# Moving the last stripe's s_j off TensorE: DVE products for all four stripes, one stripe summed on ScalarE, and the set-up order around it

A Trainium2 kernel in raw Bass, reviewed for correctness before it was run.

## The reference

~~~python
import numpy as np
import jax
import jax.numpy as jnp
def _softmax(x, axis=-1):
    return jax.nn.softmax(x, axis=axis)
def _gelu(x):
    return jax.nn.gelu(x, approximate=True)
def _silu(x):
    return jax.nn.silu(x)
def _sigmoid(x):
    return jax.nn.sigmoid(x)
def _layernorm(x, axis=-1, eps=1e-05):
    m = jnp.mean(x, axis=axis, keepdims=True)
    v = jnp.var(x, axis=axis, keepdims=True)
    return (x - m) / jnp.sqrt(v + eps)
def _scatter_add(tgt, idx, src, axis=0):
    return tgt.at[idx].add(src)
def _segment_sum(src, seg, n):
    return jax.ops.segment_sum(src, seg, n)
kernel_name = 'mk_adj_resnorm_d1_adj_r2_415a81'
def setup_inputs(seed: int=0):
    np.random.seed(seed)
    _w = jnp.asarray
    def _rec_inputs():
        import jax
        import jax.numpy as jnp
        _gk = jax.random.key(seed)
        x = 0.0002279 + 0.9999 * jax.random.normal(jax.random.fold_in(_gk, 1), (4096, 128), jnp.float32)
        _a = jax.random.bernoulli(jax.random.fold_in(_gk, 2), 0.00195312, (4096, 4096))
        _a = jnp.logical_or(_a, jnp.swapaxes(_a, -1, -2))
        _a = jnp.logical_or(_a, jnp.eye(4096, dtype=bool))
        adj = _a.astype(jnp.int32)
        return (x, adj)
    x, adj = _rec_inputs()
    def _L0_gnn_setup():
        import jax, jax.numpy as jnp
        import numpy as np
        N, D = (4096, 128)
        key = jax.random.key(seed)
        k1, k2, k3 = jax.random.split(key, 3)
        adj = jax.random.randint(k1, (N, N), 0, 2, dtype=jnp.int32)
        emb = jax.random.normal(k2, (N, D), dtype=jnp.float32)
        attn = jax.random.normal(k3, (2 * D, 1), dtype=jnp.float32)
        return {'adj': adj, 'emb': emb, 'attn': attn}
    _L0_gnn_all = _L0_gnn_setup()
    _L0_gnn_in = {k: v for k, v in _L0_gnn_all.items() if k in ('attn',)}
    del _L0_gnn_all
    return {'x': x, 'adj': adj, 'L0_gnn_attn': _L0_gnn_in['attn']}
def reference(x, adj, L0_gnn_attn):
    import jax
    import jax.numpy as jnp
    def _L0_gnn_ref(adj, emb, attn):
        import jax, jax.numpy as jnp
        import numpy as np
        N, D = (4096, 128)
        d = emb.shape[1]
        s_i = emb @ attn[:d]
        s_j = emb @ attn[d:]
        e = jax.nn.leaky_relu(s_i + s_j.T, negative_slope=0.2)
        neg_inf = jnp.float32(-1000000000.0)
        e = e + jnp.where(adj > 0, jnp.float32(0.0), neg_inf)
        alpha = jax.nn.softmax(e, axis=1)
        return alpha @ emb
    x = _layernorm(x + _L0_gnn_ref(adj, x, L0_gnn_attn), axis=-1)
    return x
_drawn_inputs = setup_inputs
def setup_inputs(seed=0):
    import zlib
    import numpy as np
    out = dict(_drawn_inputs(seed))
    spreads = {}
    factors = {}
    for name, (base, spread) in spreads.items():
        noise = np.random.default_rng([zlib.crc32(name.encode()), seed]).standard_normal(out[name].shape)
        drawn = base * np.exp(spread * noise) if base else spread * noise
        out[name] = jnp.asarray(drawn.astype(out[name].dtype))
    for name, factor in factors.items():
        out[name] = (out[name] * factor).astype(out[name].dtype)
    return out
~~~

## The kernel before

This version passed the check below.

~~~python
import concourse.bass as bass
from concourse import mybir
from contextlib import ExitStack
def gat_kernel(nc: bass.Bass, x: bass.AP, adj: bass.AP, attn: bass.AP, out: bass.AP):
    fp32 = mybir.dt.float32
    i32 = mybir.dt.int32
    u8 = mybir.dt.uint8
    u32 = mybir.dt.uint32
    ALU = mybir.AluOpType
    ACT = mybir.ActivationFunctionType
    X = mybir.AxisListType.X
    P = 128
    N, D = x.shape
    D1 = D + 1
    PITCH = D + 2
    Q = 4
    B = 32
    K = 4
    F = 2
    QC = F * B * K
    STRIPE = Q * QC
    STRIPES = N // STRIPE
    SC = F * K
    CHUNKS = STRIPES * SC
    TILES = N // P
    T = 8
    ROWS = T * P
    BLOCKS = N // ROWS
    H = 2
    UROWS = ROWS // H
    G = UROWS // B
    UNITS = STRIPES * H
    ADJ_SLOTS = 4
    BYTE_SLOTS = 4
    W_SLOTS = 8
    TURN_AT = [4, 7]
    HALVED = 2
    HC = HALVED * SC
    LAST = 5
    GROUP = 2
    SLOPE = 0.2
    EPS = 1e-5
    NEG_INF = -1e9
    LEAST = 1e-37
    MOST = 1e28
    BANK = 512
    RB = N // BANK
    S_J_COL = 2 * P
    S_I_BANK = [4, 5, 6, 0, 1, 2, 3, 7]
    WARM = 14
    adj_v = adj.rearrange("(u g a) (st q c) -> u st q a g c", g=G, a=B, q=Q, c=QC)
    xj_v = x.rearrange("(st q f b k) d -> q st b f (k d)", q=Q, f=F, b=B, k=K)
    xi_v = x.rearrange("(t p) d -> p t d", p=P)
    out_v = out.rearrange("(t p) d -> p t d", p=P)
    with ExitStack() as ctx:
        def sb(name, shape, dt):
            return ctx.enter_context(nc.sbuf_tensor(name, shape, dt))
        def sem(name):
            return ctx.enter_context(nc.semaphore(name))
        adj_in = sb("adj_in", [P, ADJ_SLOTS, G, QC], i32)
        mask_bytes = sb("mask_bytes", [P, BYTE_SLOTS, G, QC], u8)
        mask_t = sb("mask_t", [P, 2, F, ROWS, K], u8)
        weights = sb("weights", [P, W_SLOTS, ROWS], fp32)
        x_raw = sb("x_raw", [P, CHUNKS, D], fp32)
        xj = sb("xj", [P, CHUNKS, PITCH], fp32)
        q_row = sb("q_row", [P, N], fp32)
        prod = sb("prod", [P, CHUNKS, D], fp32)
        unused = sb("unused", [P, T, D], fp32)
        y = sb("y", [P, T, D], fp32)
        attn_i = sb("attn_i", [P, 1], fp32)
        attn_iw = sb("attn_iw", [P, P], fp32)
        attn_j = sb("attn_j", [P, D], fp32)
        ident = sb("ident", [P, P], fp32)
        ones = sb("ones", [P, P], fp32)
        s_j = sb("s_j", [P, CHUNKS], fp32)
        r_j = sb("r_j", [P, CHUNKS], fp32)
        d_j = sb("d_j", [P, CHUNKS], fp32)
        smax = sb("smax", [P, 2], fp32)
        shift = sb("shift", [P, 3], fp32)
        rden = sb("rden", [P, T], fp32)
        total = sb("total", [P, T], fp32)
        neg_mean = sb("neg_mean", [P, T], fp32)
        square_sum = sb("square_sum", [P, T], fp32)
        variance = sb("variance", [P, T], fp32)
        half = sb("half", [P, T], fp32)
        rstd = sb("rstd", [P, T], fp32)
        half_moments = sb("half_moments", [P, T, 6], fp32)
        moments = sb("moments", [P, T, 2], fp32)
        offset = sb("offset", [P, T], fp32)
        sig_bias = sb("sig_bias", [P, 1], fp32)
        worst = sb("worst", [P, T + 2], fp32)
        again = sb("again", [1, 1], i32)
        attn_col = sb("attn_col", [P, 1], fp32)
        attn_row = sb("attn_row", [P, D], fp32)
        s_i = sb("s_i", [P, TILES], fp32)
        neg_max = sb("neg_max", [P, 2], fp32)
        den = sb("den", [P, 2], fp32)
        deviation = sb("deviation", [P, 2], fp32)
        eps = sb("eps", [P, 1], fp32)
        xT_slot = W_SLOTS - N // ROWS
        xT = weights[:, xT_slot:, :].rearrange("p w i -> p (w i)")
        xi = prod
        rows = adj_in[:, :, :, :].rearrange("p s g c -> p s (g c)")
        adj_rows = rows[:, 0, :]
        scores = rows[:, 1, :].bitcast(fp32)
        leaky = rows[:, 2, :].bitcast(fp32)
        turned = rows[:, 3, :].bitcast(fp32)
        s_j_row = q_row
        banks = [ctx.enter_context(nc.psum_tensor(f"bank{i}", [P, BANK], fp32)) for i in range(8)]
        x_loaded = [sem(f"x_loaded{st}") for st in range(STRIPES)]
        attn_j_loaded = sem("attn_j_loaded")
        attn_loaded = sem("attn_loaded")
        first_half_loaded = sem("first_half_loaded")
        adj_loaded = [sem(f"adj_loaded{i}") for i in range(ADJ_SLOTS)]
        xi_loaded = sem("xi_loaded")
        y_free = sem("y_free")
        ident_zeroed = sem("ident_zeroed")
        consts_ready = sem("consts_ready")
        attn_wide = sem("attn_wide")
        xT_in_psum = sem("xT_in_psum")
        xT_ready = sem("xT_ready")
        s_i_in_psum = sem("s_i_in_psum")
        products_ready = sem("products_ready")
        s_j_ready = sem("s_j_ready")
        last_s_j_in_psum = sem("last_s_j_in_psum")
        first_bytes_ready = sem("first_bytes_ready")
        row_max_ready = sem("row_max_ready")
        max_turned = sem("max_turned")
        max_found = sem("max_found")
        max_spread = sem("max_spread")
        shift_ready = sem("shift_ready")
        factors_ready = sem("factors_ready")
        s_i_ready = sem("s_i_ready")
        q_ready = sem("q_ready")
        xj_scaled = sem("xj_scaled")
        bytes_ready = sem("bytes_ready")
        mask_ready = sem("mask_ready")
        weights_ready = sem("weights_ready")
        weights_used = sem("weights_used")
        tile_summed = sem("tile_summed")
        den_ready = sem("den_ready")
        rden_ready = sem("rden_ready")
        y_ready = sem("y_ready")
        total_ready = sem("total_ready")
        mean_ready = sem("mean_ready")
        squares_ready = sem("squares_ready")
        half_moments_ready = sem("half_moments_ready")
        moments_ready = sem("moments_ready")
        variance_ready = sem("variance_ready")
        rstd_ready = sem("rstd_ready")
        offset_ready = sem("offset_ready")
        out_ready = sem("out_ready")
        worst_ready = sem("worst_ready")
        worst_turned = sem("worst_turned")
        worst_found = sem("worst_found")
        again_ready = sem("again_ready")
        attn_again = sem("attn_again")
        wide_again = sem("wide_again")
        x_turned = sem("x_turned")
        x_turned_ready = sem("x_turned_ready")
        s_j_in_psum = sem("s_j_in_psum")
        s_j_row_ready = sem("s_j_row_ready")
        s_i_products = sem("s_i_products")
        adj_rows_free = sem("adj_rows_free")
        adj_rows_loaded = sem("adj_rows_loaded")
        score_step = sem("score_step")
        scores_ready = sem("scores_ready")
        probs_ready = sem("probs_ready")
        probs_turned = sem("probs_turned")
        turned_ready = sem("turned_ready")
        sum_ready = sem("sum_ready")
        row_step = sem("row_step")
        mean_again = sem("mean_again")
        squares_again = sem("squares_again")
        deviation_ready = sem("deviation_ready")
        scale_ready = sem("scale_ready")
        row_out_ready = sem("row_out_ready")
        row_stored = sem("row_stored")
        block = ctx.enter_context(nc.Block())
        @block.sync
        def _(sp):
            for st in range(STRIPES):
                for q in range(Q):
                    sp.dma_start(x_raw[B * q:B * (q + 1), st * SC:(st + 1) * SC, :].rearrange("b (f k) d -> b f (k d)", f=F),
                                 xj_v[q, st, :, :, :]).then_inc(x_loaded[st], 16)
            def load_unit(ib, u):
                for q in range(Q):
                    sp.dma_start(adj_in[B * q:B * (q + 1), u % ADJ_SLOTS, :, :],
                                 adj_v[bass.ds(ib * H + u % H, 1), u // H, q, :, :, :].rearrange("o a g c -> (o a) g c")
                                 ).then_inc(adj_loaded[u % ADJ_SLOTS], 16)
            for g, loaded in ((slice(0, G // 2), first_half_loaded), (slice(G // 2, G), adj_loaded[0])):
                for q in range(Q):
                    sp.dma_start(adj_in[B * q:B * (q + 1), 0, g, :], adj_v[0, 0, q, :, g, :]).then_inc(loaded, 16)
            for u in range(1, ADJ_SLOTS):
                load_unit(0, u)
            for u in range(ADJ_SLOTS, UNITS):
                if u == ADJ_SLOTS:
                    sp.wait_ge(first_bytes_ready, 2)
                else:
                    sp.wait_ge(bytes_ready, u - ADJ_SLOTS)
                load_unit(0, u)
            sp.wait_ge(s_j_ready, STRIPES)
            sp.dma_start(xi[:, 0:T, :], xi_v[:, 0:T, :]).then_inc(y_free, 16)
            def load_block(ib):
                for u in range(UNITS):
                    sp.wait_ge(bytes_ready, ib * UNITS + (u - ADJ_SLOTS))
                    load_unit(ib, u)
            load_block(1)
            sp.dma_start(xi[:, T:, :], xi_v[:, T:, :]).then_inc(xi_loaded, 16)
            with sp.Fori(2, BLOCKS) as ib:
                load_block(ib)
            sp.wait_ge(again_ready, 1)
            with sp.If(sp.value_load(again[0:1, 0:1], min_val=0, max_val=1) > 0):
                sp.dma_start(attn_row[:], attn[0:D, :].rearrange("d o -> o d").broadcast_to([P, D])).then_inc(attn_again, 16)
                with sp.Fori(0, TILES) as t:
                    sp.wait_ge(adj_rows_free, t + 1)
                    sp.dma_start(adj_rows, adj[bass.ds(t * P, P), :]).then_inc(adj_rows_loaded, 16)
        @block.gpsimd
        def _(pool):
            nc.gpsimd.memset(ident[:], 0.0).then_inc(ident_zeroed, 1)
            pool.dma_start(attn_j[:], attn[D:2 * D, :].rearrange("d o -> o d").broadcast_to([P, D])
                           ).then_inc(attn_j_loaded, 16)
            nc.gpsimd.memset(ones[:], 1.0)
            nc.gpsimd.memset(half[:], -0.5)
            nc.gpsimd.memset(sig_bias[:], -100.0)
            nc.gpsimd.memset(eps[:], EPS)
            nc.gpsimd.memset(worst[:], 0.0).then_inc(worst_ready, 1)
            pool.wait_ge(ident_zeroed, 1)
            nc.gpsimd.affine_select(out=ident[:], in_=ident[:], compare_op=ALU.not_equal, fill=1.0, base=0,
                                    pattern=[[-1, P]], channel_multiplier=1).then_inc(consts_ready, 1)
            pool.dma_start(attn_i[:], attn[0:D, :]).then_inc(attn_loaded, 16)
            pool.dma_start(attn_col[:], attn[D:2 * D, :]).then_inc(attn_loaded, 16)
            def statistics(call, t0, n):
                g = slice(t0, t0 + n)
                pool.wait_ge(total_ready, call + 1)
                nc.gpsimd.tensor_scalar(neg_mean[:, g], total[:, g], -1.0 / D, 0.0,
                                        ALU.mult, ALU.add).then_inc(mean_ready, 1)
                pool.wait_ge(squares_ready, call + 1)
                nc.gpsimd.tensor_scalar(variance[:, g], square_sum[:, g], 1.0 / D, EPS,
                                        ALU.mult, ALU.add).then_inc(variance_ready, 1)
                pool.wait_ge(variance_ready, call + 1)
                nc.gpsimd.tensor_tensor(rstd[:, g], variance[:, g], half[:, g], ALU.pow).then_inc(rstd_ready, 1)
                pool.wait_ge(rstd_ready, call + 1)
                nc.gpsimd.tensor_tensor(offset[:, g], neg_mean[:, g], rstd[:, g], ALU.mult).then_inc(offset_ready, 1)
            for ib in range(BLOCKS - 1):
                statistics(ib, 0, T)
            half_n = half[:, 0:GROUP]
            for g in range(T // GROUP):
                v = slice(g * GROUP, (g + 1) * GROUP)
                pool.wait_ge(moments_ready, (g + 1) * GROUP)
                nc.gpsimd.tensor_scalar(variance[:, v], moments[:, v, 1], 1.0, EPS,
                                        ALU.mult, ALU.add)
                nc.gpsimd.tensor_scalar(neg_mean[:, v], moments[:, v, 0], -1.0, 0.0,
                                        ALU.mult, ALU.add).then_inc(variance_ready, 1)
                pool.wait_ge(variance_ready, BLOCKS + g)
                nc.gpsimd.tensor_tensor(rstd[:, v], variance[:, v], half_n, ALU.pow).then_inc(rstd_ready, 1)
                pool.wait_ge(rstd_ready, BLOCKS + g)
                nc.gpsimd.tensor_tensor(offset[:, v], neg_mean[:, v], rstd[:, v], ALU.mult).then_inc(offset_ready, 1)
        @block.scalar
        def _(act):
            for m in range(CHUNKS // K):
                act.wait_ge(xT_in_psum, m + 1)
                nc.scalar.copy(xT[:, m * BANK:(m + 1) * BANK], banks[m % 4][:, :]).then_inc(xT_ready, 1)
            act.wait_ge(shift_ready, 1)
            nc.scalar.activation(d_j[:], s_j[:], ACT.Exp, bias=shift[:, 1:2], scale=SLOPE).then_inc(factors_ready, 1)
            nc.scalar.activation(r_j[:], s_j[:], ACT.Exp, bias=shift[:, 0:1], scale=1 - SLOPE)
            nc.scalar.activation(xj[:, :, D], s_j[:], ACT.Exp, bias=shift[:, 1:2], scale=SLOPE)
            q_row_v = q_row[:, :].rearrange("p (st q f b k) -> p st f k q b", q=Q, f=F, b=B, k=K)
            def s_i_piece(rb):
                act.wait_ge(s_i_in_psum, rb + 1)
                nc.scalar.activation(q_row_v[:, rb // F, rb % F, :, :, :],
                                     banks[S_I_BANK[rb]][:, :].rearrange("p (k q b) -> p k q b", k=K, q=Q),
                                     ACT.Relu, bias=shift[:, 2:3]).then_inc(s_i_ready, 1)
            def q_factors(first, last):
                nc.scalar.activation(q_row[:, first:last], q_row[:, first:last], ACT.Exp,
                                     scale=SLOPE - 1).then_inc(q_ready, 1)
            for rb in range(ROWS // BANK):
                s_i_piece(rb)
            act.wait_ge(s_i_ready, ROWS // BANK)
            q_factors(0, UROWS)
            for rb in range(3, 7):
                s_i_piece(rb)
            q_factors(UROWS, ROWS)
            def to_bytes(ib, st, first=False):
                for h in range(H):
                    u = st * H + h
                    if first and u == 0:
                        continue
                    if first and u == 2:
                        s_i_piece(2)
                        s_i_piece(7)
                    act.wait_ge(adj_loaded[u % ADJ_SLOTS], 16 * Q * (ib * (UNITS // ADJ_SLOTS) + u // ADJ_SLOTS + 1))
                    if not first:
                        act.wait_ge(mask_ready, ib * UNITS + (u - BYTE_SLOTS + 1))
                    nc.scalar.activation(mask_bytes[:, u % BYTE_SLOTS, :, :], adj_in[:, u % ADJ_SLOTS, :, :],
                                         ACT.Sigmoid, bias=sig_bias[:], scale=200.0).then_inc(bytes_ready, 1)
            def sum_rows(call, ib, t0, n):
                act.wait_ge(y_ready, ib * T + (t0 + n))
                for t in range(t0, t0 + n):
                    last = nc.scalar.activation(unused[:, t, :], y[:, t, :], ACT.Identity, accum_out=total[:, t:t + 1])
                last.then_inc(total_ready, 1)
            def sum_squares(call, t0, n):
                act.wait_ge(mean_ready, call + 1)
                for t in range(t0, t0 + n):
                    last = nc.scalar.activation(unused[:, t, :], y[:, t, :], ACT.Square, bias=neg_mean[:, t:t + 1],
                                                accum_out=square_sum[:, t:t + 1])
                last.then_inc(squares_ready, 1)
            def normalise(call, ib, t0, n):
                act.wait_ge(offset_ready, call + 1)
                for t in range(t0, t0 + n):
                    last = nc.scalar.activation(y[:, t, :], y[:, t, :], ACT.Identity, bias=offset[:, t:t + 1],
                                                scale=rstd[:, t:t + 1])
                last.then_inc(out_ready, 1)
                act.wait_ge(out_ready, call + 1)
                act.wait_ge(xi_loaded, 16)
                act.dma_start(out_v[:, bass.ds(ib * T + t0, n), :], y[:, t0:t0 + n, :]).then_inc(y_free, 16)
            to_bytes(0, 0, first=True)
            to_bytes(0, 1, first=True)
            to_bytes(0, 2)
            act.wait_ge(s_i_ready, RB)
            q_factors(ROWS, N)
            to_bytes(0, 3)
            with act.Fori(1, BLOCKS) as ib:
                to_bytes(ib, 0)
                to_bytes(ib, 1)
                sum_rows(ib - 1, ib - 1, 0, T)
                to_bytes(ib, 2)
                sum_squares(ib - 1, 0, T)
                to_bytes(ib, 3)
                normalise(ib - 1, ib - 1, 0, T)
            ib = BLOCKS - 1
            for g in range(T // GROUP):
                normalise(ib + g, ib, g * GROUP, GROUP)
            act.wait_ge(y_free, 16 * (1 + ib + T // GROUP))
            act.wait_ge(again_ready, 1)
            with act.If(act.value_load(again[0:1, 0:1], min_val=0, max_val=1) > 0):
                for m in range(TILES // 4):
                    act.wait_ge(x_turned, m + 1)
                    nc.scalar.copy(turned[:, m * BANK:(m + 1) * BANK], banks[m % 4][:, :]).then_inc(x_turned_ready, 1)
                for rb in range(RB):
                    act.wait_ge(s_j_in_psum, rb + 1)
                    nc.scalar.copy(s_j_row[:, rb * BANK:(rb + 1) * BANK], banks[rb][:, :]).then_inc(s_j_row_ready, 1)
                with act.Fori(0, TILES) as t:
                    act.wait_ge(scores_ready, t + 1)
                    nc.scalar.activation(scores, scores, ACT.Exp, bias=neg_max[:, 1:2],
                                         accum_out=den[:, 0:1]).then_inc(probs_ready, 1)
                    for m in range(CHUNKS // 4):
                        act.wait_ge(probs_turned, t * (CHUNKS // 4) + (m + 1))
                        nc.scalar.copy(turned[:, m * BANK:(m + 1) * BANK], banks[m % 4][:, :]).then_inc(turned_ready, 1)
                    act.wait_ge(mean_again, t + 1)
                    nc.scalar.activation(unused[:, 0, :], y[:, 0, :], ACT.Square, bias=neg_mean[:, 0:1],
                                         accum_out=square_sum[:, 0:1]).then_inc(squares_again, 1)
                    act.wait_ge(squares_again, t + 1)
                    nc.scalar.activation(deviation[:, 0:1], square_sum[:, 0:1], ACT.Sqrt, bias=eps[:],
                                         scale=1.0 / D).then_inc(deviation_ready, 1)
                    act.wait_ge(scale_ready, t + 1)
                    nc.scalar.activation(y[:, 1, :], y[:, 0, :], ACT.Identity, bias=offset[:, 0:1],
                                         scale=deviation[:, 1:2]).then_inc(row_out_ready, 1)
                    act.wait_ge(row_out_ready, t + 1)
                    act.dma_start(out[bass.ds(t * P, P), :], y[:, 1, :]).then_inc(row_stored, 16)
                    act.wait_ge(row_stored, 16 * t + 16)
        @block.vector
        def _(dve):
            dve.wait_ge(attn_j_loaded, 16)
            for st in range(STRIPES):
                if st < STRIPES - 1:
                    dve.wait_ge(x_loaded[st], 16 * Q)
                    c = slice(st * SC, (st + 1) * SC)
                    nc.vector.tensor_tensor(prod[:, c, :], x_raw[:, c, :], attn_j[:].unsqueeze(1).broadcast_to([P, SC, D]),
                                            ALU.mult).then_inc(products_ready, 1)
                if st == 0:
                    dve.wait_ge(attn_loaded, 32)
                    dve.wait_ge(consts_ready, 1)
                    nc.vector.tensor_scalar(attn_iw[:], ones[:], attn_i[:], None, ALU.mult).then_inc(attn_wide, 1)
                else:
                    c = slice((st - 1) * SC, st * SC)
                    dve.wait_ge(products_ready, st)
                    nc.vector.reduce_sum(s_j[:, c], prod[:, c, :], X).then_inc(s_j_ready, 1)
            def first_bytes(half):
                g = slice(half * G // 2, (half + 1) * G // 2)
                dve.wait_ge(adj_loaded[0] if half else first_half_loaded, 16 * Q)
                nc.vector.tensor_scalar(mask_bytes[:, 0, g, :], adj_in[:, 0, g, :], 0.0, None,
                                        ALU.is_gt).then_inc(first_bytes_ready, 1)
            dve.wait_ge(last_s_j_in_psum, 1)
            nc.vector.tensor_copy(s_j[:, CHUNKS - SC:CHUNKS], banks[7][:, S_J_COL:S_J_COL + SC]).then_inc(s_j_ready, 1)
            dve.wait_ge(s_j_ready, STRIPES)
            nc.vector.reduce_max(smax[:, 0:1], s_j[:], X).then_inc(row_max_ready, 1)
            first_bytes(0)
            dve.wait_ge(max_turned, 1)
            nc.vector.reduce_max(smax[0:1, 1:2], banks[7][0:1, 0:P], X).then_inc(max_found, 1)
            dve.wait_ge(max_spread, 1)
            nc.vector.tensor_scalar(shift[:, 0:1], banks[7][:, P:P + 1], SLOPE - 1, None, ALU.mult)
            nc.vector.tensor_scalar(shift[:, 1:2], banks[7][:, P:P + 1], -SLOPE, None, ALU.mult)
            nc.vector.tensor_copy(shift[:, 2:3], banks[7][:, P:P + 1]).then_inc(shift_ready, 1)
            def scale_xj(st):
                c = slice(st * SC, (st + 1) * SC)
                nc.vector.tensor_tensor(xj[:, c, 0:D], x_raw[:, c, :], d_j[:, c].unsqueeze(2).broadcast_to([P, SC, D]),
                                        ALU.mult).then_inc(xj_scaled, 1)
            def turn_unit(ib, st, h, first=False):
                u = st * H + h
                if first:
                    dve.wait_ge(first_bytes_ready, 2)
                else:
                    dve.wait_ge(bytes_ready, ib * UNITS + u)
                src = mask_bytes[:, u % BYTE_SLOTS, :, :].bitcast(u32).rearrange("p g (f w) -> p g f w", w=B)
                dst = mask_t[:, st % 2, :, :, :].rearrange("p f i k -> p f (i k)").bitcast(u32)
                nc.vector.transpose(dst[:, :, h * UROWS:(h + 1) * UROWS].rearrange("p f (g a) -> p g f a", a=B),
                                    src).then_inc(mask_ready, 1)
            def residual(ib, final=False):
                dve.wait_ge(y_free, 16 * ib + 16)
                for t in range(T):
                    if t < T - 1:
                        dve.wait_ge(tile_summed, ib * (T - 1) + (t + 1))
                    else:
                        dve.wait_ge(weights_used, ib * CHUNKS + CHUNKS)
                    nc.vector.tensor_scalar(rden[:, t:t + 1], banks[t][:, D:D1], LEAST, None, ALU.max).then_inc(den_ready, 1)
                    dve.wait_ge(den_ready, ib * T + (t + 1))
                    nc.vector.reciprocal(rden[:, t:t + 1], rden[:, t:t + 1]).then_inc(rden_ready, 1)
                    dve.wait_ge(rden_ready, ib * T + (t + 1))
                    nc.vector.scalar_tensor_tensor(y[:, t, :], banks[t][:, 0:D], rden[:, t:t + 1],
                                                   xi[:, bass.ds(ib * T + t, 1), :].rearrange("p o d -> p (o d)"),
                                                   ALU.mult, ALU.add).then_inc(y_ready, 1)
                    if final:
                        dve.wait_ge(y_ready, ib * T + (t + 1))
                        nc.vector.bn_stats(half_moments[:, t, :], y[:, t, :]).then_inc(half_moments_ready, 1)
                        dve.wait_ge(half_moments_ready, t + 1)
                        nc.vector.bn_aggr(moments[:, t, :], half_moments[:, t, :]).then_inc(moments_ready, 1)
                dve.wait_ge(worst_ready, ib + 1)
                nc.vector.tensor_tensor(worst[:, 0:T], worst[:, 0:T], rden[:], ALU.max).then_inc(worst_ready, 1)
            def weigh(ib, c, rows, first=False):
                if not first or c >= W_SLOTS:
                    dve.wait_ge(weights_used, ib * CHUNKS + (c - W_SLOTS + 1))
                nc.vector.scalar_tensor_tensor(
                    weights[:, c % W_SLOTS, rows], q_row[:, bass.ds(ib * ROWS + rows.start, rows.stop - rows.start)],
                    r_j[:, c:c + 1], mask_t[:, c // SC % 2, c % SC // K, rows, c % K],
                    ALU.max, ALU.mult).then_inc(weights_ready, 1)
            def stripe(ib, st, first=False, final=False):
                dve.wait_ge(mask_ready, ib * UNITS + (st + 1) * H)
                for s in range(SC):
                    c = st * SC + s
                    weigh(ib, c, slice(0, ROWS), first)
                    if s in TURN_AT and not (final and st == STRIPES - 1):
                        dve.wait_ge(weights_ready, ib * CHUNKS + (st * SC + HC))
                        if st + 1 < STRIPES:
                            turn_unit(ib, st + 1, TURN_AT.index(s))
                        else:
                            turn_unit(ib + 1, 0, TURN_AT.index(s))
                    if first and s == 2 and st + 1 < STRIPES:
                        scale_xj(st + 1)
                    if not first and c == W_SLOTS - LAST - 1:
                        residual(ib - 1)
            for st in range(HALVED):
                for h in range(H):
                    if st == 0:
                        if h == 0:
                            dve.wait_ge(factors_ready, 1)
                            scale_xj(0)
                            first_bytes(1)
                        turn_unit(0, 0, h, first=h == 0)
                        dve.wait_ge(q_ready, h + 1)
                    dve.wait_ge(mask_ready, st * H + h + 1)
                    for s in range(SC):
                        if st == 0 and h == 0 and s == xT_slot:
                            dve.wait_ge(s_i_in_psum, RB)
                        weigh(0, st * SC + s, slice(h * UROWS, (h + 1) * UROWS), first=True)
                        if h == 0 and s == SC // 2:
                            scale_xj(st + 1)
                        if h == 1 and s in TURN_AT:
                            if st >= 1:
                                dve.wait_ge(weights_ready, 2 * st * SC)
                            turn_unit(0, st + 1, TURN_AT.index(s))
            for st in range(HALVED, STRIPES):
                stripe(0, st, first=True)
            dve.wait_ge(q_ready, H + 1)
            with dve.Fori(1, BLOCKS - 1) as ib:
                for st in range(STRIPES):
                    stripe(ib, st)
            for st in range(STRIPES):
                stripe(BLOCKS - 1, st, final=True)
            residual(BLOCKS - 1, final=True)
            dve.wait_ge(worst_ready, BLOCKS + 1)
            nc.vector.reduce_max(worst[:, T:T + 1], worst[:, 0:T], X).then_inc(worst_found, 1)
            dve.wait_ge(worst_turned, 1)
            nc.vector.reduce_max(worst[0:1, T + 1:T + 2], banks[0][0:1, 0:P], X).then_inc(worst_found, 1)
            dve.wait_ge(worst_found, 2)
            nc.vector.tensor_scalar(again[:], worst[0:1, T + 1:T + 2], MOST, None, ALU.is_gt).then_inc(again_ready, 1)
            dve.wait_ge(again_ready, 1)
            with dve.If(dve.value_load(again[0:1, 0:1], min_val=0, max_val=1) > 0):
                dve.wait_ge(attn_again, 16)
                nc.vector.tensor_scalar(attn_iw[:], ones[:], attn_col[:], None, ALU.mult).then_inc(wide_again, 1)
                nc.vector.tensor_tensor(leaky.rearrange("p (t d) -> p t d", t=TILES), xi[:],
                                        attn_row[:].unsqueeze(1).broadcast_to([P, TILES, D]),
                                        ALU.mult).then_inc(s_i_products, 1)
                dve.wait_ge(s_i_products, 1)
                nc.vector.reduce_sum(s_i[:], leaky.rearrange("p (t d) -> p t d", t=TILES), X).then_inc(adj_rows_free, 1)
                dve.wait_ge(adj_rows_free, 1)
                dve.wait_ge(s_j_row_ready, RB)
                with dve.Fori(0, TILES) as t:
                    nc.vector.tensor_scalar(scores, s_j_row[:], s_i[:, bass.ds(t, 1)], None, ALU.add).then_inc(score_step, 1)
                    dve.wait_ge(score_step, t * 4 + 1)
                    nc.vector.scalar_tensor_tensor(leaky, scores, SLOPE, scores, ALU.mult, ALU.max).then_inc(score_step, 1)
                    dve.wait_ge(score_step, t * 4 + 2)
                    dve.wait_ge(adj_rows_loaded, 16 * t + 16)
                    nc.vector.tensor_scalar(scores, adj_rows, 0.0, NEG_INF, ALU.is_le, ALU.mult).then_inc(adj_rows_free, 1)
                    dve.wait_ge(adj_rows_free, t + 2)
                    nc.vector.tensor_tensor(scores, scores, leaky, ALU.add).then_inc(score_step, 1)
                    dve.wait_ge(score_step, t * 4 + 3)
                    nc.vector.reduce_max(neg_max[:, 0:1], scores, X).then_inc(score_step, 1)
                    dve.wait_ge(score_step, t * 4 + 4)
                    nc.vector.tensor_scalar(neg_max[:, 1:2], neg_max[:, 0:1], -1.0, None, ALU.mult).then_inc(scores_ready, 1)
                    dve.wait_ge(sum_ready, t + 1)
                    nc.vector.reciprocal(den[:, 1:2], den[:, 0:1]).then_inc(row_step, 1)
                    dve.wait_ge(row_step, t * 4 + 1)
                    nc.vector.scalar_tensor_tensor(y[:, 0, :], banks[4][:, 0:D], den[:, 1:2],
                                                   xi[:, bass.ds(t, 1), :].rearrange("p o d -> p (o d)"),
                                                   ALU.mult, ALU.add).then_inc(row_step, 1)
                    dve.wait_ge(row_step, t * 4 + 2)
                    nc.vector.reduce_sum(total[:, 0:1], y[:, 0, :], X).then_inc(row_step, 1)
                    dve.wait_ge(row_step, t * 4 + 3)
                    nc.vector.tensor_scalar(neg_mean[:, 0:1], total[:, 0:1], -1.0 / D, None, ALU.mult).then_inc(mean_again, 1)
                    dve.wait_ge(deviation_ready, t + 1)
                    nc.vector.reciprocal(deviation[:, 1:2], deviation[:, 0:1]).then_inc(row_step, 1)
                    dve.wait_ge(row_step, t * 4 + 4)
                    nc.vector.tensor_tensor(offset[:, 0:1], neg_mean[:, 0:1], deviation[:, 1:2],
                                            ALU.mult).then_inc(scale_ready, 1)
                    dve.wait_ge(row_stored, 16 * t + 16)
        @block.tensor
        def _(pe):
            pe.wait_ge(consts_ready, 1)
            for _ in range(WARM):
                nc.tensor.transpose(banks[7][:, 0:P], ident[:], ident[:])
            def turn_x(m):
                if m % F == 0:
                    pe.wait_ge(x_loaded[m // F], 16 * Q)
                if m >= 4:
                    pe.wait_ge(xT_ready, m - 3)
                for k in range(K):
                    last = nc.tensor.transpose(banks[m % 4][:, k * P:(k + 1) * P], x_raw[:, m * K + k, :], ident[:])
                last.then_inc(xT_in_psum, 1)
            def s_i_piece(rb):
                pe.wait_ge(attn_wide, 1)
                pe.wait_ge(xT_ready, rb + 1)
                nc.tensor.matmul(banks[S_I_BANK[rb]][:, :], attn_iw[:], xT[:, rb * BANK:(rb + 1) * BANK],
                                 start=True, stop=True).then_inc(s_i_in_psum, 1)
            for m in range(CHUNKS // K):
                turn_x(m)
                if m in (2, 4, 5):
                    s_i_piece((2, 4, 5).index(m))
            pe.wait_ge(xT_ready, CHUNKS // K)
            for s in range(SC):
                c = CHUNKS - SC + s
                last = nc.tensor.matmul(banks[7][:, S_J_COL + s:S_J_COL + s + 1], xT[:, c * P:(c + 1) * P],
                                        attn_col[:], start=True, stop=True)
            last.then_inc(last_s_j_in_psum, 1)
            s_i_piece(3)
            pe.wait_ge(row_max_ready, 1)
            nc.tensor.transpose(banks[7][0:1, 0:P], smax[:, 0:1], ident[:]).then_inc(max_turned, 1)
            s_i_piece(4)
            pe.wait_ge(max_found, 1)
            nc.tensor.matmul(banks[7][:, P:P + 1], ones[0:1, :], smax[0:1, 1:2], start=True, stop=True).then_inc(max_spread, 1)
            s_i_piece(5)
            s_i_piece(6)
            pe.wait_ge(shift_ready, 1)
            s_i_piece(7)
            def product(c, t):
                return nc.tensor.matmul(banks[t][:, 0:D1], weights[:, c % W_SLOTS, t * P:(t + 1) * P],
                                        xj[:, c, 0:D1], start=(c == 0), stop=(c == CHUNKS - 1))
            def row_block(ib, first=False):
                for c in range(HC if first else 0, CHUNKS - LAST):
                    if first and c % SC == 0:
                        pe.wait_ge(xj_scaled, c // SC + 1)
                    pe.wait_ge(weights_ready, ib * CHUNKS + (HC + c + 1))
                    for t in range(T):
                        if c == 0:
                            pe.wait_ge(y_ready, (ib - 1) * T + (t + 1))
                        last = product(c, t)
                    last.then_inc(weights_used, 1)
                for t in range(T):
                    for c in range(CHUNKS - LAST, CHUNKS):
                        if t == 0:
                            pe.wait_ge(weights_ready, ib * CHUNKS + (HC + c + 1))
                        last = product(c, t)
                        if t == T - 1:
                            last.then_inc(weights_used, 1)
                    if t < T - 1:
                        last.then_inc(tile_summed, 1)
            for st in range(HALVED):
                pe.wait_ge(xj_scaled, st + 1)
                for h in range(H):
                    if st == 0:
                        pe.wait_ge(s_i_ready, RB if h else RB - 2)
                    for s in range(SC):
                        pe.wait_ge(weights_ready, (st * H + h) * SC + s + 1)
                        for t in range(h * T // H, (h + 1) * T // H):
                            last = product(st * SC + s, t)
                        if h == H - 1:
                            last.then_inc(weights_used, 1)
            row_block(0, first=True)
            with pe.Fori(1, BLOCKS) as ib:
                row_block(ib)
            pe.wait_ge(worst_found, 1)
            nc.tensor.transpose(banks[0][0:1, 0:P], worst[:, T:T + 1], ident[:]).then_inc(worst_turned, 1)
            pe.wait_ge(again_ready, 1)
            with pe.If(pe.value_load(again[0:1, 0:1], min_val=0, max_val=1) > 0):
                for m in range(TILES // 4):
                    if m >= 4:
                        pe.wait_ge(x_turned_ready, m - 3)
                    for k in range(4):
                        last = nc.tensor.transpose(banks[m % 4][:, k * P:(k + 1) * P], xi[:, m * 4 + k, :], ident[:])
                    last.then_inc(x_turned, 1)
                pe.wait_ge(x_turned_ready, TILES // 4)
                pe.wait_ge(wide_again, 1)
                for rb in range(RB):
                    nc.tensor.matmul(banks[rb][:, :], attn_iw[:], turned[:, rb * BANK:(rb + 1) * BANK],
                                     start=True, stop=True).then_inc(s_j_in_psum, 1)
                pe.wait_ge(s_j_row_ready, RB)
                with pe.Fori(0, TILES) as t:
                    pe.wait_ge(probs_ready, t + 1)
                    for m in range(CHUNKS // 4):
                        if m >= 4:
                            pe.wait_ge(turned_ready, t * (CHUNKS // 4) + (m - 3))
                        for k in range(4):
                            c = m * 4 + k
                            last = nc.tensor.transpose(banks[m % 4][:, k * P:(k + 1) * P],
                                                       scores[:, c * P:(c + 1) * P], ident[:])
                        last.then_inc(probs_turned, 1)
                    pe.wait_ge(turned_ready, t * (CHUNKS // 4) + CHUNKS // 4)
                    for c in range(CHUNKS):
                        last = nc.tensor.matmul(banks[4][:, 0:D], turned[:, c * P:(c + 1) * P], xi[:, c, :],
                                                start=(c == 0), stop=(c == CHUNKS - 1))
                    last.then_inc(sum_ready, 1)
_INS = ['x', 'adj', 'L0_gnn_attn']
def kernel(**inputs):
    import numpy as _np
    import concourse.bacc as _bacc
    from concourse import mybir as _mybir
    from concourse.bass_utils import run_bass_kernel_spmd as _run
    nc = _bacc.Bacc("TRN2", target_bir_lowering=False, num_devices=1)
    arrays, args = {}, []
    for name in _INS:
        a = _np.ascontiguousarray(inputs[name])
        arrays[f"in_{name}_dram"] = a
        args.append(nc.dram_tensor(f"in_{name}_dram", a.shape, _mybir.dt.from_np(a.dtype), kind="ExternalInput").ap())
    args.append(nc.dram_tensor("out_0_dram", (4096, 128), _mybir.dt.float32, kind="ExternalOutput").ap())
    gat_kernel(nc, *args)
    r = _run(nc, [arrays], core_ids=[0])
    return r.results[0]["out_0_dram"]
~~~

## The change

The score vector s_j is now built the same way for all four stripes of x: VectorE multiplies each stripe by the broadcast `attn_j`, and the products are summed along the free dimension. VectorE sums stripes 0, 1 and 3, and ScalarE sums stripe 2 with `accum_out` between its xT copies, which spreads the load. TensorE no longer computes the last stripe through xT and `attn_col`, so its wait, its eight one-column matmuls and the copy out of bank 7 disappear. `attn_col` is loaded only in the rare fallback, and the GpSimd queue builds the identity before it issues its loads.

~~~diff
--- before.py
+++ after.py
@@ -44,9 +44,9 @@
     LEAST = 1e-37
     MOST = 1e28
     BANK = 512
     RB = N // BANK
-    S_J_COL = 2 * P
+    S_J_BY_ACT = 2
     S_I_BANK = [4, 5, 6, 0, 1, 2, 3, 7]
     WARM = 14
     adj_v = adj.rearrange("(u g a) (st q c) -> u st q a g c", g=G, a=B, q=Q, c=QC)
     xj_v = x.rearrange("(st q f b k) d -> q st b f (k d)", q=Q, f=F, b=B, k=K)
@@ -121,9 +121,9 @@
         xT_ready = sem("xT_ready")
         s_i_in_psum = sem("s_i_in_psum")
         products_ready = sem("products_ready")
         s_j_ready = sem("s_j_ready")
-        last_s_j_in_psum = sem("last_s_j_in_psum")
+        s_j_by_act_ready = sem("s_j_by_act_ready")
         first_bytes_ready = sem("first_bytes_ready")
         row_max_ready = sem("row_max_ready")
         max_turned = sem("max_turned")
         max_found = sem("max_found")
@@ -198,9 +198,9 @@
                     sp.wait_ge(first_bytes_ready, 2)
                 else:
                     sp.wait_ge(bytes_ready, u - ADJ_SLOTS)
                 load_unit(0, u)
-            sp.wait_ge(s_j_ready, STRIPES)
+            sp.wait_ge(row_max_ready, 1)
             sp.dma_start(xi[:, 0:T, :], xi_v[:, 0:T, :]).then_inc(y_free, 16)
             def load_block(ib):
                 for u in range(UNITS):
                     sp.wait_ge(bytes_ready, ib * UNITS + (u - ADJ_SLOTS))
@@ -210,27 +210,27 @@
             with sp.Fori(2, BLOCKS) as ib:
                 load_block(ib)
             sp.wait_ge(again_ready, 1)
             with sp.If(sp.value_load(again[0:1, 0:1], min_val=0, max_val=1) > 0):
+                sp.dma_start(attn_col[:], attn[D:2 * D, :]).then_inc(attn_again, 16)
                 sp.dma_start(attn_row[:], attn[0:D, :].rearrange("d o -> o d").broadcast_to([P, D])).then_inc(attn_again, 16)
                 with sp.Fori(0, TILES) as t:
                     sp.wait_ge(adj_rows_free, t + 1)
                     sp.dma_start(adj_rows, adj[bass.ds(t * P, P), :]).then_inc(adj_rows_loaded, 16)
         @block.gpsimd
         def _(pool):
             nc.gpsimd.memset(ident[:], 0.0).then_inc(ident_zeroed, 1)
-            pool.dma_start(attn_j[:], attn[D:2 * D, :].rearrange("d o -> o d").broadcast_to([P, D])
-                           ).then_inc(attn_j_loaded, 16)
             nc.gpsimd.memset(ones[:], 1.0)
             nc.gpsimd.memset(half[:], -0.5)
             nc.gpsimd.memset(sig_bias[:], -100.0)
             nc.gpsimd.memset(eps[:], EPS)
             nc.gpsimd.memset(worst[:], 0.0).then_inc(worst_ready, 1)
             pool.wait_ge(ident_zeroed, 1)
             nc.gpsimd.affine_select(out=ident[:], in_=ident[:], compare_op=ALU.not_equal, fill=1.0, base=0,
                                     pattern=[[-1, P]], channel_multiplier=1).then_inc(consts_ready, 1)
+            pool.dma_start(attn_j[:], attn[D:2 * D, :].rearrange("d o -> o d").broadcast_to([P, D])
+                           ).then_inc(attn_j_loaded, 16)
             pool.dma_start(attn_i[:], attn[0:D, :]).then_inc(attn_loaded, 16)
-            pool.dma_start(attn_col[:], attn[D:2 * D, :]).then_inc(attn_loaded, 16)
             def statistics(call, t0, n):
                 g = slice(t0, t0 + n)
                 pool.wait_ge(total_ready, call + 1)
                 nc.gpsimd.tensor_scalar(neg_mean[:, g], total[:, g], -1.0 / D, 0.0,
@@ -260,8 +260,13 @@
         def _(act):
             for m in range(CHUNKS // K):
                 act.wait_ge(xT_in_psum, m + 1)
                 nc.scalar.copy(xT[:, m * BANK:(m + 1) * BANK], banks[m % 4][:, :]).then_inc(xT_ready, 1)
+                if m == CHUNKS // K - F:
+                    act.wait_ge(products_ready, S_J_BY_ACT + 1)
+                    for c in range(S_J_BY_ACT * SC, (S_J_BY_ACT + 1) * SC):
+                        last = nc.scalar.activation(unused[:, 0, :], prod[:, c, :], ACT.Identity, accum_out=s_j[:, c:c + 1])
+                    last.then_inc(s_j_by_act_ready, 1)
             act.wait_ge(shift_ready, 1)
             nc.scalar.activation(d_j[:], s_j[:], ACT.Exp, bias=shift[:, 1:2], scale=SLOPE).then_inc(factors_ready, 1)
             nc.scalar.activation(r_j[:], s_j[:], ACT.Exp, bias=shift[:, 0:1], scale=1 - SLOPE)
             nc.scalar.activation(xj[:, :, D], s_j[:], ACT.Exp, bias=shift[:, 1:2], scale=SLOPE)
@@ -360,31 +365,32 @@
                     act.dma_start(out[bass.ds(t * P, P), :], y[:, 1, :]).then_inc(row_stored, 16)
                     act.wait_ge(row_stored, 16 * t + 16)
         @block.vector
         def _(dve):
+            def sum_products(st):
+                c = slice(st * SC, (st + 1) * SC)
+                dve.wait_ge(products_ready, st + 1)
+                nc.vector.reduce_sum(s_j[:, c], prod[:, c, :], X).then_inc(s_j_ready, 1)
             dve.wait_ge(attn_j_loaded, 16)
             for st in range(STRIPES):
-                if st < STRIPES - 1:
-                    dve.wait_ge(x_loaded[st], 16 * Q)
-                    c = slice(st * SC, (st + 1) * SC)
-                    nc.vector.tensor_tensor(prod[:, c, :], x_raw[:, c, :], attn_j[:].unsqueeze(1).broadcast_to([P, SC, D]),
-                                            ALU.mult).then_inc(products_ready, 1)
+                dve.wait_ge(x_loaded[st], 16 * Q)
+                c = slice(st * SC, (st + 1) * SC)
+                nc.vector.tensor_tensor(prod[:, c, :], x_raw[:, c, :], attn_j[:].unsqueeze(1).broadcast_to([P, SC, D]),
+                                        ALU.mult).then_inc(products_ready, 1)
                 if st == 0:
-                    dve.wait_ge(attn_loaded, 32)
+                    dve.wait_ge(attn_loaded, 16)
                     dve.wait_ge(consts_ready, 1)
                     nc.vector.tensor_scalar(attn_iw[:], ones[:], attn_i[:], None, ALU.mult).then_inc(attn_wide, 1)
-                else:
-                    c = slice((st - 1) * SC, st * SC)
-                    dve.wait_ge(products_ready, st)
-                    nc.vector.reduce_sum(s_j[:, c], prod[:, c, :], X).then_inc(s_j_ready, 1)
+                elif st - 1 != S_J_BY_ACT:
+                    sum_products(st - 1)
+            sum_products(STRIPES - 1)
             def first_bytes(half):
                 g = slice(half * G // 2, (half + 1) * G // 2)
                 dve.wait_ge(adj_loaded[0] if half else first_half_loaded, 16 * Q)
                 nc.vector.tensor_scalar(mask_bytes[:, 0, g, :], adj_in[:, 0, g, :], 0.0, None,
                                         ALU.is_gt).then_inc(first_bytes_ready, 1)
-            dve.wait_ge(last_s_j_in_psum, 1)
-            nc.vector.tensor_copy(s_j[:, CHUNKS - SC:CHUNKS], banks[7][:, S_J_COL:S_J_COL + SC]).then_inc(s_j_ready, 1)
-            dve.wait_ge(s_j_ready, STRIPES)
+            dve.wait_ge(s_j_ready, STRIPES - 1)
+            dve.wait_ge(s_j_by_act_ready, 1)
             nc.vector.reduce_max(smax[:, 0:1], s_j[:], X).then_inc(row_max_ready, 1)
             first_bytes(0)
             dve.wait_ge(max_turned, 1)
             nc.vector.reduce_max(smax[0:1, 1:2], banks[7][0:1, 0:P], X).then_inc(max_found, 1)
@@ -485,9 +491,9 @@
             dve.wait_ge(worst_found, 2)
             nc.vector.tensor_scalar(again[:], worst[0:1, T + 1:T + 2], MOST, None, ALU.is_gt).then_inc(again_ready, 1)
             dve.wait_ge(again_ready, 1)
             with dve.If(dve.value_load(again[0:1, 0:1], min_val=0, max_val=1) > 0):
-                dve.wait_ge(attn_again, 16)
+                dve.wait_ge(attn_again, 32)
                 nc.vector.tensor_scalar(attn_iw[:], ones[:], attn_col[:], None, ALU.mult).then_inc(wide_again, 1)
                 nc.vector.tensor_tensor(leaky.rearrange("p (t d) -> p t d", t=TILES), xi[:],
                                         attn_row[:].unsqueeze(1).broadcast_to([P, TILES, D]),
                                         ALU.mult).then_inc(s_i_products, 1)
@@ -545,14 +551,8 @@
             for m in range(CHUNKS // K):
                 turn_x(m)
                 if m in (2, 4, 5):
                     s_i_piece((2, 4, 5).index(m))
-            pe.wait_ge(xT_ready, CHUNKS // K)
-            for s in range(SC):
-                c = CHUNKS - SC + s
-                last = nc.tensor.matmul(banks[7][:, S_J_COL + s:S_J_COL + s + 1], xT[:, c * P:(c + 1) * P],
-                                        attn_col[:], start=True, stop=True)
-            last.then_inc(last_s_j_in_psum, 1)
             s_i_piece(3)
             pe.wait_ge(row_max_ready, 1)
             nc.tensor.transpose(banks[7][0:1, 0:P], smax[:, 0:1], ident[:]).then_inc(max_turned, 1)
             s_i_piece(4)
~~~

## The check

The check is the build for the chip, then a run in the instruction-level simulator with its race detector on. The run must end, and the outputs must be finite and agree with the reference within bounds. The ways it can end:

A. it passes
B. a data race: two accesses to the same memory (SBUF, PSUM or DRAM) that nothing orders, a PSUM bank conflict among them
C. a semaphore race: a wait that different increments can meet, or an increment or clear that is not ordered with a wait and can change what the wait sees
D. deadlock or hang: instructions wait on each other for ever, whether the build finds the cycle, the simulator stops, or the run times out
E. NaN or inf turns up in an output or on the way
F. wrong values: finite, but they differ from the reference by more than the check allows
G. a read of memory that was never written or still holds another tile's data, or an access out of bounds
H. the build refuses the kernel: no space, an operand or instruction that the hardware rules do not allow, or a check of the builder such as low-precision accumulation
I. the chip stops the program with an error

## The review, before the run

**PSUM banks 0–3: xT transposes against the s_i matmuls (highest risk).**
- `turn_x(m)` writes `banks[m % 4]`. ScalarE copies that bank out and raises `xT_ready` to m+1.
- `s_i_piece(rb)` writes `banks[S_I_BANK[rb]]`, with `S_I_BANK = [4, 5, 6, 0, 1, 2, 3, 7]`. Its only ScalarE wait is `pe.wait_ge(xT_ready, rb + 1)`. That covers its xT operand, not the earlier reader of its output bank.
- Pieces 0–2 use banks 4–6, which the transposes never touch, so they are safe.
- Piece 3 writes bank 0, last filled by `turn_x(4)`. ScalarE's copy of it finishes at `xT_ready` = 5. Piece 3 waits for 4, and `turn_x(7)` also waits only for `m - 3` = 4. The other TensorE waits by then (`consts_ready`, `x_loaded`, `attn_wide`) say nothing about copy 4.
- The old code had `pe.wait_ge(xT_ready, CHUNKS // K)`, a wait for 8, before the s_j matmuls. It also freed banks 0–3 for pieces 3–6. The change removes it with the matmuls.
- Pieces 4 and 5 (banks 1 and 2, copies 5 and 6) come after `row_max_ready`. That follows `s_j_by_act_ready`, raised on ScalarE after copy 6, so they stay ordered.
- Piece 6 writes bank 3, last filled by `turn_x(7)`, whose copy raises `xT_ready` to 8. Piece 6 waits for 7. Copy 7 now runs after the new sums and after `s_j_by_act_ready`, so the maximum chain does not cover it.
- Piece 7 waits for 8, but comes after piece 6.

So a TensorE write and a ScalarE read of bank 0, and again of bank 3, have no ordering between them. The Trainium skill's PSUM page says such a pair on one bank and quadrant is a collision. In likely timing the copies finish first, so values may well be right, but an ordering-based detector still reports the pair.

**`unused[:, 0, :]`.** Eight back-to-back ScalarE activations write this one slice with no wait between them. `sum_rows` uses `unused[:, t, :]`, a separate slice per trip. Elsewhere the kernel puts waits even between same-engine reuses, such as `weights_ready` before `turn_unit`. This is a second suspect; indexing by c − 16 would remove it.

**Counts and deadlock.**
- `products_ready` reaches 4. `sum_products(st)` waits st+1 and ScalarE waits 3.
- `s_j_ready` gets increments for stripes 0, 1 and 3, which meets `STRIPES - 1` = 3.
- ScalarE's wait at m = 6 needs only the products through stripe 2, which depend on `x_loaded[0]` to `x_loaded[2]`, `attn_j`, `attn_i` and the constants. No cycle was found.
- `attn_loaded` gets one DMA and is waited at 16. `attn_again` gets two and is waited at 32.

**s_j and prod.**
- `reduce_max` waits for both s_j producers. ScalarE's later reads of s_j come after `shift_ready`.
- The xi DMA over `prod` now waits `row_max_ready`, which follows both the DVE and the ScalarE reads of `prod`.

**xT over weights slots 4–7.** `dve.wait_ge(s_i_in_psum, RB)` still precedes the first weight write there.

**Bank 7.** Warm-up, maximum transpose, spread and piece 7 keep their order through `max_found`, `max_spread` and `shift_ready`.

**Shapes and initialisation.** `accum_out` into `[P, 1]` fp32 without clearing matches the passing `sum_rows`. `attn_col` is read only in the fallback, after its load.

**Numerics.** fp32 sums of 128 products replace an fp32 matmul for one stripe; the difference is negligible.

**Least trust:** `s_i_piece(3)` right after the transpose loop. It needs `xT_ready` ≥ 5 for bank 0 and waits for 4. `s_i_piece(6)` has the same gap, 8 against 7.

Chances: A 7%, B 87%, C 2%, D 1%, E 0.5%, F 1%, G 0.5%, H 0.5%, I 0.5%.

Forecast: B.

## The result

The version failed with a data race.

~~~text
PsumBankConflict: PSUM bank conflict (core 0): PE WRITE(bank0) and the earlier Activation READ(bank0) both use PSUM bank 0, partitions 0-31, and nothing orders them: the earlier instruction is Activation instruction #5 and engine PE is only synchronized with Activation instructions through #4. Two engines may not access one 2048-byte PSUM bank within the same 32-partition quadrant at the same time, reads included and whether or not their bytes overlap (here partitions 0-127 on Activation and 0-127 on PE): the bank is one single-ported RAM per partition and the hardware does not arbitrate. On trn2 the NEFF runs to completion and NRT reports TRAINIUM_NC_ERROR_TYPE_PSUM_COLLISION (NRT_EXEC_COMPLETED_WITH_ERR, code 1004), a colliding read can return corrupted data and a colliding Activation or DVE write is mostly dropped; measured for every pairing of a PE write, an Activation read or write and a DVE read or write in one block, clean across quadrants and across banks. Order the two with a semaphore wait, or put them on different banks. (neuron-cc's scheduler fences such pairs, in a pass concourse does not run; Tile serializes the accesses to each PSUM bank.)
Prior Instruction I-455 : ACT TensorCopy wait:S[xT_in_psum]>=5 out=[dt.float32@weights_set+6144:[[8192, 128], [1, 512]]] in=[dt.float32@bank0_set:[[512, 128], [1, 512]]]  update:S[xT_ready]++1
Current Instruction I-1609 :  PE Matmult wait:S[xT_ready]>=4 out=[dt.float32@bank0_set:[[512, 128], [1, 512]]] in=[dt.float32@weights_set+5632:[[8192, 128], [1, 512]], dt.float32@attn_iw_set:[[128, 128], [1, 128]]] start_tensor_calc=True stop_tensor_calc=True tile_size=(128, 128) tile_position=(0, 0)  update:S[s_i_in_psum]++1
~~~

## The repair

A later version passed the same check. Against the failing version:

~~~diff
--- before.py
+++ after.py
@@ -263,8 +263,9 @@
                 nc.scalar.copy(xT[:, m * BANK:(m + 1) * BANK], banks[m % 4][:, :]).then_inc(xT_ready, 1)
                 if m == CHUNKS // K - F:
                     act.wait_ge(products_ready, S_J_BY_ACT + 1)
-                    for c in range(S_J_BY_ACT * SC, (S_J_BY_ACT + 1) * SC):
-                        last = nc.scalar.activation(unused[:, 0, :], prod[:, c, :], ACT.Identity, accum_out=s_j[:, c:c + 1])
+                    for s in range(SC):
+                        c = S_J_BY_ACT * SC + s
+                        last = nc.scalar.activation(unused[:, s, :], prod[:, c, :], ACT.Identity, accum_out=s_j[:, c:c + 1])
                     last.then_inc(s_j_by_act_ready, 1)
             act.wait_ge(shift_ready, 1)
             nc.scalar.activation(d_j[:], s_j[:], ACT.Exp, bias=shift[:, 1:2], scale=SLOPE).then_inc(factors_ready, 1)
@@ -545,8 +546,9 @@
                 last.then_inc(xT_in_psum, 1)
             def s_i_piece(rb):
                 pe.wait_ge(attn_wide, 1)
-                pe.wait_ge(xT_ready, rb + 1)
-                nc.tensor.matmul(banks[S_I_BANK[rb]][:, :], attn_iw[:], xT[:, rb * BANK:(rb + 1) * BANK],
+                bank = S_I_BANK[rb]
+                pe.wait_ge(xT_ready, max(rb + 1, bank + 5 if bank < 4 else 0))
+                nc.tensor.matmul(banks[bank][:, :], attn_iw[:], xT[:, rb * BANK:(rb + 1) * BANK],
                                  start=True, stop=True).then_inc(s_i_in_psum, 1)
             for m in range(CHUNKS // K):
                 turn_x(m)
~~~

## Which parts matter

Each of these was run through the same check:

- only the part of the repair at lines 266 to 267 (from `for c in range(S_J_BY_ACT * SC, (S_J_BY_ACT + 1) * SC):`) of the failing version: failed with a data race, as before
- only the part of the repair at lines 548 to 549 (from `pe.wait_ge(xT_ready, rb + 1)`) of the failing version: failed with a data race ("RaceCondition: Single-core race (core 0) / WRITE(unused) without proper synchronization with prior op WRITE(unused) which is Activation instruction #8, but this WRITE is only synchronized with Activation instructions through #3. / Prior Instruction I-461 : ACT Activation wait:S[products_ready]>=3 out=[dt.float32@unused_set:[[1024, 128], [1, 128]], dt.float32@s_j_set+16:[[32, 128], [1, 1]]] in=[dt.float32@prod_set+2048:[[4096, 128], [1, 128]], 0, 1, 0] func=ActivationFunctionType.Identity ")

## Why

**Two separate faults.** The version contains two kinds of data race. The check reported the PSUM bank conflict. The run with only the TensorE part of the repair shows the other.

**The bank conflict.** `turn_x(m)` transposes into `banks[m % 4]`, and ScalarE copies that bank into xT, raising `xT_ready` to m + 1. `s_i_piece(rb)` then writes `banks[S_I_BANK[rb]]`, which is bank 0 for rb = 3.

The message identifies both instructions. xT starts at weights slot 4, element 4096.
- The ScalarE copy writes at 6144, and (6144 − 4096) / 512 = 4, so it is the copy of m = 4. It waits for `xT_in_psum` ≥ 5, reads bank 0 and raises `xT_ready` to 5.
- The matmul reads xT at 5632, and (5632 − 4096) / 512 = 3, so it is piece 3.

Piece 3 waits `pe.wait_ge(xT_ready, rb + 1)`, which is 4. That covers its operand, not the last reader of its output bank. `turn_x(7)`, just before it, also waits only for `m - 3` = 4. TensorE therefore knows ScalarE through #4, while the copy is #5.

The version before was safe because `pe.wait_ge(xT_ready, CHUNKS // K)`, a wait for 8, stood ahead of `s_i_piece(3)`. The wait was written for the one-column s_j matmuls, but it also freed banks 0 to 3. It was deleted along with them.

By reading, piece 6 has the same gap. It writes bank 3, whose last copy raises `xT_ready` to 8, and waits for 7. The maximum chain does not help, because `s_j_by_act_ready` is raised before that copy. No tool message names this pair. Pieces 4 and 5 are ordered by `row_max_ready`, which follows `s_j_by_act_ready` and so the copies of m = 5 and m = 6.

**The race on `unused`.** The change adds eight ScalarE activations that all write `unused[:, 0, :]`, with no wait between them. With seven copies before them, the first sum is ScalarE instruction #8. The message's prior instruction writes `s_j` at 16, which is c = 16, that first sum. The later write is synchronized only through #3. This fits ScalarE's wait for `xT_in_psum` ≥ 7: `turn_x(6)` raises that count after waiting for `xT_ready` ≥ 3. The printed message is cut off before the later instruction; the second sum is the natural reading.

**The repair.** `max(rb + 1, bank + 5 if bank < 4 else 0)` gives waits of 5, 6, 7 and 8 for pieces 3 to 6, each the count at which that bank's last copy is complete. This restores a real ordering, so it is a cure. `turn_x(7)` stands before piece 3 on TensorE, and ScalarE's copies and sums wait for nothing that TensorE issues after it, so these waits add no cycle.

`unused[:, s, :]` gives each sum its own slice. `SC` and `T` are both 8, so the slices fit. Nothing in the kernel reads `unused`, so this part removes an overlap that could not alter a result.

The runs of the parts settle that both are needed. With only the `unused` part the check failed with a data race as before. With only the TensorE part it failed on `unused`.

The moved loads, the `attn_again` count of 32, and the `products_ready` and `s_j_ready` counts are untouched by the repair, and the repaired version passed with them; whether that run entered the fallback that uses `attn_again` is not shown. Not settled: whether raising the wait of piece 3 alone would leave a report on bank 3 (not run).

## On a chip

The bank conflict could do harm: the tool message and the Trainium skill's page "PSUM — Partial Sum Buffer" both say that a TensorE write overlapping a ScalarE read in one bank and quadrant raises `PSUM_COLLISION` (status 1004), and that the read can return wrong data, here in xT and so in s_i. Whether the two would overlap in time on a chip was not run. The race on `unused` is one that, by the code, only the checker minds, since no instruction reads that buffer.

## The review in hindsight

The forecast and the cause were right. The deciding step was to ask, for each s_i piece, which ScalarE copy last read its output bank, and to compare that count with the wait: "It needs `xT_ready` ≥ 5 for bank 0 and waits for 4." The review also found the deleted line that had supplied the ordering, and followed the maximum chain to show which pieces it still covered.

The `unused` slice was called "a second suspect". The run with only the TensorE part of the repair shows that it is a failure in its own right, and the indexing that the review proposed is the one in the repair.

One unsupported sentence is "In likely timing the copies finish first, so values may well be right". No number supports it. When `xT_ready` reaches 4, the copy of m = 4 may only be starting, while TensorE may need just the four transposes of `turn_x(7)` before piece 3, if stripe 3 of x has arrived and `turn_x(6)` is done.

## What to carry to other kernels

When a change deletes work from one engine, list everything that each deleted wait ordered, not only the operand it was written for. For every PSUM bank that is written again, compare the wait's count with the count at which the bank's last reader on another engine finishes; a wait sized for an input may be too small for the output bank. Give each unwaited ScalarE instruction its own slice of a scratch output, because the race detector reports a write of one over a write of another even where nothing reads the bytes.
